# Widening the dispatched token rows of both expert layers to 576 bytes, with SBUF made up by moving three setup tensors into the early scope

A Trainium2 kernel in raw Bass, reviewed for correctness before it was run.

## The reference

~~~python
import numpy as np
import jax
import jax.numpy as jnp
def _softmax(x, axis=-1):
    return jax.nn.softmax(x, axis=axis)
def _gelu(x):
    return jax.nn.gelu(x, approximate=True)
def _silu(x):
    return jax.nn.silu(x)
def _sigmoid(x):
    return jax.nn.sigmoid(x)
def _layernorm(x, axis=-1, eps=1e-05):
    m = jnp.mean(x, axis=axis, keepdims=True)
    v = jnp.var(x, axis=axis, keepdims=True)
    return (x - m) / jnp.sqrt(v + eps)
def _scatter_add(tgt, idx, src, axis=0):
    return tgt.at[idx].add(src)
def _segment_sum(src, seg, n):
    return jax.ops.segment_sum(src, seg, n)
kernel_name = 'mk_adaln_ffn_d2_seqx_r8_23f270'
def setup_inputs(seed: int=0):
    np.random.seed(seed)
    _w = jnp.asarray
    def _rec_inputs():
        import jax
        import jax.numpy as jnp
        _rk = jax.random.key(seed)
        x = -0.0002919 + 1 * jax.random.normal(jax.random.fold_in(_rk, 1), (2, 512, 128), jnp.float32)
        _lenS = 512 - jax.random.randint(jax.random.fold_in(_rk, 7), (2,), 0, max(1, 512 // 4) + 1, jnp.int32)
        _lenS2 = 512 - jax.random.randint(jax.random.fold_in(_rk, 8), (2,), 0, max(1, 512 // 4) + 1, jnp.int32)
        cond_1024 = 0.0061147 + 1.02565 * jax.random.normal(jax.random.fold_in(_rk, 11), (2, 128), jnp.float32)
        _validS = jnp.arange(512)[None, :] < _lenS[:, None]
        _validS2 = jnp.arange(512)[None, :] < _lenS2[:, None]
        _causal = jnp.tril(jnp.ones((512, 512), dtype=bool))
        mask_Bx1x1xS_ff0 = jnp.where(jnp.ones((2, 1, 1, 512), dtype=bool), 0.0, -1000000000.0).astype(jnp.float32)
        return (x, cond_1024, mask_Bx1x1xS_ff0)
    x, cond_1024, mask_Bx1x1xS_ff0 = _rec_inputs()
    def _L0_cond_setup():
        import jax, jax.numpy as jnp
        import numpy as np
        EMBED = 128
        HEADS = 16
        HDIM = EMBED // HEADS
        MASK_OUT = -10000.0
        def _split_heads(t):
            B, T, _ = t.shape
            return t.reshape(B, T, HEADS, HDIM).transpose(0, 2, 1, 3)
        key = jax.random.key(seed)
        ks = jax.random.split(key, 12)
        B, S = (4, 1023)
        scale = 0.02
        return {'word_hidden_states': jax.random.normal(ks[0], (B, S, EMBED), jnp.float32), 'image_hidden_states': jax.random.normal(ks[1], (B, EMBED), jnp.float32), 'attention_mask': jnp.zeros((B, 1, 1, S), jnp.float32), 'c_attn_w': jax.random.normal(ks[2], (EMBED, 3 * EMBED), jnp.float32) * scale, 'c_attn_b': jnp.zeros((3 * EMBED,), jnp.float32), 'c_proj_w': jax.random.normal(ks[3], (EMBED, EMBED), jnp.float32) * scale, 'c_proj_b': jnp.zeros((EMBED,), jnp.float32), 'uk_w': jax.random.normal(ks[4], (EMBED, EMBED), jnp.float32) * scale, 'uk_b': jnp.zeros((EMBED,), jnp.float32), 'uv_w': jax.random.normal(ks[5], (EMBED, EMBED), jnp.float32) * scale, 'uv_b': jnp.zeros((EMBED,), jnp.float32)}
    _L0_cond_all = _L0_cond_setup()
    _L0_cond_in = {k: v for k, v in _L0_cond_all.items() if k in ('c_attn_w', 'c_attn_b', 'c_proj_w', 'c_proj_b', 'uk_w', 'uk_b', 'uv_w', 'uv_b')}
    del _L0_cond_all
    def _L0_ffn_setup():
        import jax, jax.numpy as jnp
        import numpy as np
        D_MODEL = 128
        D_HIDDEN = 512
        NUM_EXPERT = 8
        TOP_K = 2
        B, N = (1, 1024)
        def _expert_mlp(x, W1, b1, W2, b2, W3, b3):
            h = jax.nn.gelu(jnp.einsum('bnd,dh->bnh', x, W1) + b1, approximate=False)
            h = jax.nn.gelu(jnp.einsum('bnh,hk->bnk', h, W2) + b2, approximate=False)
            return jnp.einsum('bnh,hd->bnd', h, W3) + b3
        key = jax.random.key(seed)
        ks = jax.random.split(key, 8)
        s1 = 1.0 / np.sqrt(D_MODEL)
        s2 = 1.0 / np.sqrt(D_HIDDEN)
        return {'x': jax.random.normal(ks[0], (B, N, D_MODEL), jnp.float32), 'expert_tokens': jax.random.normal(ks[1], (NUM_EXPERT, D_MODEL), jnp.float32), 'W1': jax.random.normal(ks[2], (NUM_EXPERT, D_MODEL, D_HIDDEN), jnp.float32) * s1, 'b1': jnp.zeros((NUM_EXPERT, D_HIDDEN), jnp.float32), 'W2': jax.random.normal(ks[3], (NUM_EXPERT, D_HIDDEN, D_HIDDEN), jnp.float32) * s2, 'b2': jnp.zeros((NUM_EXPERT, D_HIDDEN), jnp.float32), 'W3': jax.random.normal(ks[4], (NUM_EXPERT, D_HIDDEN, D_MODEL), jnp.float32) * s2, 'b3': jnp.zeros((NUM_EXPERT, D_MODEL), jnp.float32)}
    _L0_ffn_all = _L0_ffn_setup()
    _L0_ffn_in = {k: v for k, v in _L0_ffn_all.items() if k in ('expert_tokens', 'W1', 'b1', 'W2', 'b2', 'W3', 'b3')}
    del _L0_ffn_all
    def _L1_cond_setup():
        import jax, jax.numpy as jnp
        import numpy as np
        import math
        IN_F = 128
        OUT_F = 128
        B = 16
        L = 512
        key = jax.random.key(seed)
        k1, k2, k3 = jax.random.split(key, 3)
        Efou = jax.random.normal(k1, (B, L, IN_F), dtype=jnp.float32)
        y = jax.random.normal(k2, (B, IN_F), dtype=jnp.float32)
        weight = jax.random.normal(k3, (1, OUT_F, IN_F, 1), dtype=jnp.float32)
        return {'Efou': Efou, 'y': y, 'weight': weight}
    _L1_cond_all = _L1_cond_setup()
    _L1_cond_in = {k: v for k, v in _L1_cond_all.items() if k in ('weight',)}
    del _L1_cond_all
    def _L1_ffn_setup():
        import jax, jax.numpy as jnp
        import numpy as np
        N_EXP = 8
        TOP_K = 2
        CAPACITY_FACTOR = 1.25
        key = jax.random.key(seed)
        ks = jax.random.split(key, 5)
        B, T, D = (4, 128, 128)
        H = 4 * D
        E = N_EXP
        x = jax.random.normal(ks[0], (B, T, D), jnp.float32)
        gate_w = jax.random.normal(ks[1], (D, E), jnp.float32) * 0.02
        c_fc = jax.random.normal(ks[2], (E, D, H), jnp.float32) * 0.02
        fc_bias = jnp.zeros((E, 1, H), jnp.float32)
        c_proj = jax.random.normal(ks[3], (E, H, D), jnp.float32) * 0.02
        proj_bias = jnp.zeros((E, 1, D), jnp.float32)
        return dict(x=x, gate_w=gate_w, c_fc=c_fc, fc_bias=fc_bias, c_proj=c_proj, proj_bias=proj_bias)
    _L1_ffn_all = _L1_ffn_setup()
    _L1_ffn_in = {k: v for k, v in _L1_ffn_all.items() if k in ('gate_w', 'c_fc', 'fc_bias', 'c_proj', 'proj_bias')}
    del _L1_ffn_all
    return {'x': x, 'cond_1024': cond_1024, 'mask_Bx1x1xS_ff0': mask_Bx1x1xS_ff0, 'L0_cond_c_attn_w': _L0_cond_in['c_attn_w'], 'L0_cond_c_attn_b': _L0_cond_in['c_attn_b'], 'L0_cond_c_proj_w': _L0_cond_in['c_proj_w'], 'L0_cond_c_proj_b': _L0_cond_in['c_proj_b'], 'L0_cond_uk_w': _L0_cond_in['uk_w'], 'L0_cond_uk_b': _L0_cond_in['uk_b'], 'L0_cond_uv_w': _L0_cond_in['uv_w'], 'L0_cond_uv_b': _L0_cond_in['uv_b'], 'L0_ffn_expert_tokens': _L0_ffn_in['expert_tokens'], 'L0_ffn_W1': _L0_ffn_in['W1'], 'L0_ffn_b1': _L0_ffn_in['b1'], 'L0_ffn_W2': _L0_ffn_in['W2'], 'L0_ffn_b2': _L0_ffn_in['b2'], 'L0_ffn_W3': _L0_ffn_in['W3'], 'L0_ffn_b3': _L0_ffn_in['b3'], 'L1_cond_weight': _L1_cond_in['weight'], 'L1_ffn_gate_w': _L1_ffn_in['gate_w'], 'L1_ffn_c_fc': _L1_ffn_in['c_fc'], 'L1_ffn_fc_bias': _L1_ffn_in['fc_bias'], 'L1_ffn_c_proj': _L1_ffn_in['c_proj'], 'L1_ffn_proj_bias': _L1_ffn_in['proj_bias']}
def reference(x, cond_1024, mask_Bx1x1xS_ff0, L0_cond_c_attn_w, L0_cond_c_attn_b, L0_cond_c_proj_w, L0_cond_c_proj_b, L0_cond_uk_w, L0_cond_uk_b, L0_cond_uv_w, L0_cond_uv_b, L0_ffn_expert_tokens, L0_ffn_W1, L0_ffn_b1, L0_ffn_W2, L0_ffn_b2, L0_ffn_W3, L0_ffn_b3, L1_cond_weight, L1_ffn_gate_w, L1_ffn_c_fc, L1_ffn_fc_bias, L1_ffn_c_proj, L1_ffn_proj_bias):
    import jax
    import jax.numpy as jnp
    def _L0_cond_ref(word_hidden_states, image_hidden_states, attention_mask, c_attn_w, c_attn_b, c_proj_w, c_proj_b, uk_w, uk_b, uv_w, uv_b):
        import jax, jax.numpy as jnp
        import numpy as np
        EMBED = 128
        HEADS = 16
        HDIM = EMBED // HEADS
        MASK_OUT = -10000.0
        def _split_heads(t):
            B, T, _ = t.shape
            return t.reshape(B, T, HEADS, HDIM).transpose(0, 2, 1, 3)
        B, S, _ = word_hidden_states.shape
        qkv = word_hidden_states @ c_attn_w + c_attn_b
        q_word, k_word, v_word = jnp.split(qkv, 3, axis=-1)
        img = image_hidden_states[:, None, :]
        k_img = img @ uk_w.T + uk_b
        v_img = img @ uv_w.T + uv_b
        k = jnp.concatenate([k_img, k_word], axis=1)
        v = jnp.concatenate([v_img, v_word], axis=1)
        q = _split_heads(q_word)
        k = _split_heads(k)
        v = _split_heads(v)
        scores = jnp.einsum('bhqd,bhkd->bhqk', q, k) / jnp.sqrt(jnp.float32(HDIM))
        qi = jnp.arange(S)[:, None]
        kj = jnp.arange(S + 1)[None, :]
        causal = kj <= qi + 1
        scores = jnp.where(causal[None, None], scores, jnp.float32(MASK_OUT))
        zero_col = jnp.zeros(attention_mask.shape[:-1] + (1,), attention_mask.dtype)
        mask = jnp.concatenate([zero_col, attention_mask], axis=-1)
        scores = scores + mask
        attn = jax.nn.softmax(scores, axis=-1)
        out = jnp.einsum('bhqk,bhkd->bhqd', attn, v)
        out = out.transpose(0, 2, 1, 3).reshape(B, S, EMBED)
        out = out @ c_proj_w + c_proj_b
        return out
    def _L0_ffn_ref(x, expert_tokens, W1, b1, W2, b2, W3, b3):
        import jax, jax.numpy as jnp
        import numpy as np
        D_MODEL = 128
        D_HIDDEN = 512
        NUM_EXPERT = 8
        TOP_K = 2
        B, N = (1, 1024)
        def _expert_mlp(x, W1, b1, W2, b2, W3, b3):
            h = jax.nn.gelu(jnp.einsum('bnd,dh->bnh', x, W1) + b1, approximate=False)
            h = jax.nn.gelu(jnp.einsum('bnh,hk->bnk', h, W2) + b2, approximate=False)
            return jnp.einsum('bnh,hd->bnd', h, W3) + b3
        scores = jnp.einsum('bnd,ed->bne', x, expert_tokens)
        _, topk_idx = jax.lax.top_k(scores, TOP_K)
        outputs = jnp.zeros_like(x)
        num_expert = W1.shape[0]
        for i in range(num_expert):
            w = jnp.mean((topk_idx == i).astype(x.dtype), axis=-1, keepdims=True)
            y = _expert_mlp(x, W1[i], b1[i], W2[i], b2[i], W3[i], b3[i])
            outputs = outputs + y * w
        return outputs
    def _L1_cond_ref(Efou, y, weight):
        import jax, jax.numpy as jnp
        import numpy as np
        import math
        IN_F = 128
        OUT_F = 128
        B = 16
        L = 512
        b, img_size, in_f = Efou.shape
        out_f = weight.shape[1]
        scale = 1.0 / math.sqrt(in_f)
        w = scale * weight[:, :, :, 0] * y[:, None, :]
        dnorm = jax.lax.rsqrt(jnp.sum(w * w, axis=2, keepdims=True) + 1e-08)
        w = w * dnorm
        E = Efou.reshape(b, in_f, img_size)
        x = jnp.einsum('boi,bil->bol', w, E)
        return x.reshape(b, img_size, out_f)
    def _L1_ffn_ref(x, gate_w, c_fc, fc_bias, c_proj, proj_bias):
        import jax, jax.numpy as jnp
        import numpy as np
        N_EXP = 8
        TOP_K = 2
        CAPACITY_FACTOR = 1.25
        B, T, D = x.shape
        n = B * T
        E, k = (N_EXP, TOP_K)
        cap = int(CAPACITY_FACTOR * n * k / E)
        xt = x.reshape(n, D)
        logits = xt @ gate_w
        top_logits, top_idx = jax.lax.top_k(logits, k)
        masked = jnp.full_like(logits, -jnp.inf)
        masked = masked.at[jnp.arange(n)[:, None], top_idx].set(top_logits)
        router_probs = jax.nn.softmax(masked, axis=-1)
        exp_mask = jax.nn.one_hot(top_idx, E, dtype=jnp.int32)
        exp_mask = jnp.transpose(exp_mask, (1, 0, 2))
        exp_rank = jnp.cumsum(exp_mask.reshape(k * n, E), axis=0) - 1
        exp_rank = exp_rank.reshape(k, n, E)
        exp_mask = exp_mask * (exp_rank < cap).astype(jnp.int32)
        used_capacity = jnp.sum(exp_mask, axis=(0, 1))
        exp_rank = jnp.sum(exp_mask * exp_rank, axis=-1)
        exp_weights = exp_mask.astype(x.dtype) * router_probs[None]
        rank_oh = jax.nn.one_hot(exp_rank, cap, dtype=x.dtype)
        cb_weight = jnp.einsum('kne,knc->nec', exp_weights, rank_oh)
        sec_mask = (cb_weight != 0).astype(x.dtype)
        exp_batches = jnp.einsum('nec,nd->ecd', sec_mask, xt)
        h = jnp.einsum('ecd,edh->ech', exp_batches, c_fc) + fc_bias
        h = jax.nn.gelu(h, approximate=False)
        exp_out = jnp.einsum('ech,ehd->ecd', h, c_proj) + proj_bias
        out = jnp.einsum('nec,ecd->nd', cb_weight, exp_out)
        return out.reshape(B, T, D)
    x = x + _L0_ffn_ref(_L0_cond_ref(x, cond_1024, mask_Bx1x1xS_ff0, L0_cond_c_attn_w, L0_cond_c_attn_b, L0_cond_c_proj_w, L0_cond_c_proj_b, L0_cond_uk_w, L0_cond_uk_b, L0_cond_uv_w, L0_cond_uv_b), L0_ffn_expert_tokens, L0_ffn_W1, L0_ffn_b1, L0_ffn_W2, L0_ffn_b2, L0_ffn_W3, L0_ffn_b3)
    x = x + _L1_ffn_ref(_L1_cond_ref(x, cond_1024, L1_cond_weight), L1_ffn_gate_w, L1_ffn_c_fc, L1_ffn_fc_bias, L1_ffn_c_proj, L1_ffn_proj_bias)
    return x
_drawn_inputs = setup_inputs
def setup_inputs(seed=0):
    import zlib
    import numpy as np
    out = dict(_drawn_inputs(seed))
    spreads = {'L0_cond_c_attn_b': (0.0, 0.615),
     'L0_cond_c_proj_b': (0.0, 0.1),
     'L0_cond_uk_b': (0.0, 0.8),
     'L0_cond_uv_b': (0.0, 0.8),
     'L0_ffn_b1': (0.0, 0.358),
     'L0_ffn_b2': (0.0, 0.1),
     'L0_ffn_b3': (0.0, 0.1),
     'L1_ffn_fc_bias': (0.0, 0.47),
     'L1_ffn_proj_bias': (0.0, 0.1)}
    factors = {'L0_cond_c_attn_w': 2.936, 'L0_cond_uk_w': 8.0, 'L0_cond_uv_w': 5.741, 'L0_ffn_W1': 2.865}
    for name, (base, spread) in spreads.items():
        noise = np.random.default_rng([zlib.crc32(name.encode()), seed]).standard_normal(out[name].shape)
        drawn = base * np.exp(spread * noise) if base else spread * noise
        out[name] = jnp.asarray(drawn.astype(out[name].dtype))
    for name, factor in factors.items():
        out[name] = (out[name] * factor).astype(out[name].dtype)
    return out
~~~

## The kernel before

This version passed the check below.

Parts that the change does not touch are left out, as marked.

~~~python
from contextlib import ExitStack
import concourse.bass as bass
from concourse import mybir
ALU = mybir.AluOpType
ACT = mybir.ActivationFunctionType
F32 = mybir.dt.float32
BF16 = mybir.dt.bfloat16
F16 = mybir.dt.float16
I32 = mybir.dt.int32
U32 = mybir.dt.uint32
AX_X = mybir.AxisListType.X
P = 128
B, S, D = 2, 512, 128
R = S // P
H, HD = 16, 8
G = 4
NG = H // G
KC = S // P
E = 8
HID = 512
HC = HID // P
SM_SCALE = float(HD) ** -0.5
MASKED = -30000.0
Q_PART = (0, 0, 0, 1, 1, 2)
K_PART = (0, 1, 2, 0, 1, 0)
ROWS = len(Q_PART) * HD
MASK_ROW = 64
MAX_ROW = 96
SLOTS = 4
ONES2 = 1.0 + 16256 / 2 ** 23
IMG = 32
LEAD = 7
GATHERED = 3
SLOTS0 = B * S
NB = (2 * B * S + E * (P - 1) + LEAD) // P
CAP = int(1.25 * B * S * 2 / E)
CT = -(-CAP // P)
LAST = CAP - (CT - 1) * P
CLEAR_RUN = 4
N_CLEAR0 = 4
N_CLEAR = 2
IN_UP = 16.0
W_UP = 128.0
DOWN = 1.0 / (IN_UP * W_UP)
PRODUCTS = ((0, 0), (0, 1), (1, 0))
W_TILES = HC * HC + 2 * HC
PAIRS = E // 2
W3_FIRST = HC + (PAIRS - 1) * HC
LAST_PAIR = W3_FIRST + HC
W_RING = 4
DUMP1 = E * CAP
EARLY = 2
PREPARED = 5
ROW_B1, ROW_B2, ROW_FC, ROW_QK, ROW_UK, ROW_PROJ, ROW_UV, ROW_ET, ROW_IMG = (
    0, E * HC, 2 * E * HC, 3 * E * HC, 3 * E * HC + 2, 3 * E * HC + 3, 3 * E * HC + 4,
    3 * E * HC + 5, 3 * E * HC + 5 + E)
N_ROWS = ROW_IMG + B
def score_units():
    out = []
    for kc in range(KC):
        heads = 1 if kc < 2 else kc if kc == 2 else 4
        out += [(kc, heads, j) for j in range(0, G, heads)]
    return out
UNITS = score_units()
NU = len(UNITS)
P_RING = 8
O_RING = 6
LAG = 2
def build(nc, x, cond, mask, attn_w, attn_b, proj_w, proj_b, uk_w, uk_b, uv_w, uv_b,
          et, W1, b1, W2, b2, W3, b3, l1w, gate_w, c_fc, fc_b, c_proj, pr_b, out):
    ctx = ExitStack()
    with ctx:
        def dram(name, shape, dt):
            return nc.dram_tensor(name, shape, dt).ap()
        def sem(name):
            return ctx.enter_context(nc.semaphore(name))
        q_rows_d = [dram(f"q_rows{b}", (ROWS, H, S), BF16) for b in range(B)]
        k_rows_d = [dram(f"k_rows{b}", (ROWS, H, IMG + S), BF16) for b in range(B)]
        FREE1 = 1 + 2 * B * S
        x0_d = dram("x0_slots", (E * SLOTS0, 2 * D + 2), F16)
        x1_d = dram("x1_slots", (DUMP1 + 2 * B * S, D + 1), F32)
        y0_d = dram("y0_rows", (FREE1, D), F32)
        y1_d = dram("y1_rows", (FREE1 + E * CT * P, D), F32)
        def sb(name, shape, dt=F32, stack=ctx):
            return stack.enter_context(nc.sbuf_tensor(name, shape, dt))
        with ExitStack() as pre:
            early = sb("early", [P, 4, H, 32], F32, pre)
            hsel, place, onec, vplace = (early[:, n] for n in range(4))
            k32 = sb("k32", [P, B, IMG + S], F32, pre)
            xT = sb("xT", [P, B, S], F32, pre)
            q32 = sb("q32", [P, B, S], F32, pre)
            part = sb("part", [P, 2 * B, 3, IMG + S], BF16, pre)
            wqkv = sb("wqkv", [P, 3 * D], F32, pre)
            wqk = sb("wqk", [P, 2, D], F32, pre)
            rows_own = sb("rows_own", [P, D], F32, pre)
            mask_sb = sb("mask_sb", [B, S], F32, pre)
            mres = sb("mres", [B, S], F32, pre)
            vb_bc = sb("vb_bc", [P, D], F32, pre)
            cond_bc = sb("cond_bc", [P, B, D], F32, pre)
            res = sb("res", [P, 2, IMG + S], F32, pre)
            lw_sb, sq_sb, uk_sb, uv_sb, ukT, uvT = (
                sb(n, [P, P], F32, pre)[:, :] for n in ("lw", "sq", "uk", "uv", "ukT", "uvT"))
        w2_sb = [[sb(f"w2_sb{k}{q}", [P, E * HID], F16) for q in range(2)] for k in range(HC)]
        zeros = w2_sb[HC - 1][1][:, 2 * 2 * HID:]
        w1_all = [sb(f"w1_sb{q}", [P, E * HID], F16) for q in range(2)]
        w1_sb = [[w1_all[q][:, m * E * P:(m + 1) * E * P] for q in range(2)] for m in range(HC)]
        w_ring = [sb(f"w_ring{n}", [P, E * P]) for n in range(W_RING)]
        x_sb = sb("x_sb", [P, B, R, D])
        sent = sb("sent", [P, B, 2, R, D + 1])
        ident = sb("ident", [P, P])
        identh = sb("identh", [P, P], F16)
        identb = sb("identb", [P, P], BF16)
        tri = sb("tri", [P, P], BF16)
        onesb = sb("onesb", [P, P], BF16)
        cols = sb("cols", [P, N_ROWS])
        gate_sb = sb("gate_sb", [P, E])
        wc_sb = sb("wc_sb", [P, B, P])
        wcT_sb = sb("wcT_sb", [P, B, P])
        iota_e = sb("iota_e", [P, R, E])
        base0 = sb("base0", [P, E])
        tcut = sb("tcut", [1, E, SLOTS0 // P])
        bidx = sb("bidx", [1, NB, E])
        warm = sb("warm", [P, 2])
        dump = sb("dump", [P, 2 * B * R])
        rank_d = sb("rank_d", [P, 2, B, R])
        lg = sb("lg", [P, B, R, E])
        free_row = sb("free_row", [P, E, CT])
        is_free = sb("is_free", [P, CT])
        top_v = sb("top_v", [P, B, R, 8])
        top_i = sb("top_i", [P, B, R, 8], U32)
# ... lines 131 to 145 left out
        sel = sb("sel", [P, B, R, E])
        slot_no = sb("slot_no", [P, CAP], F16)
        nbge = sb("nbge", [1, E, SLOTS0 // P])
        nblk = sb("nblk", [1, E])
        cumb = sb("cumb", [1, E])
        ended = sb("ended", [1, NB, E])
        endblk = sb("endblk", [1, NB, E])
        tabf = sb("tabf", [1, 5, NB])
        tab = sb("tab", [1, 2, NB], I32)
        with ExitStack() as at:
            p_ring = sb("p_ring", [P, P_RING, S], F32, at)
            o_sb = sb("o_sb", [P, O_RING, S], F32, at)
            onT = sb("onT", [P, R, P], F32, at)
            aT = sb("aT", [P, R, P], F32, at)
            pimg = sb("pimg", [P, 2, S], F32, at)
            mpart = sb("mpart", [B, 3, S], BF16, at)
            zero_row = sb("zero_row", [3, S], BF16, at)
            fill = sb("fill", [P, 3], F32, at)
            mrow = sb("mrow", [3 * G, 2, S], BF16, at)
            on_sb = sb("on_sb", [P, 2, H, HD], F32, at)
            mA = sb("mA", [P, B, KC, H], F32, at)
            qr = sb("qr", [P, SLOTS, G, S], BF16, at)
            kr = sb("kr", [P, SLOTS, G, IMG + S], BF16, at)
            rows_sb = sb("rows_sb", [P, D], F32, at)
            proj_sb = sb("proj_sb", [P, D], F32, at)
            nrm = sb("nrm", [P, B, 8], F32, at)
            causal_a = sb("causal_a", [P, P], BF16, at)
            hmask = sb("hmask", [P, H], F32, at)
            head_of = sb("head_of", [P, H], F32, at)
            v_sb = sb("v_sb", [P, B, KC, H, HD + 1], F32, at)
            vimg = sb("vimg", [P, B], F32, at)
            kimg_bd = sb("kimg_bd", [P, B, H], F32, at)
            vimg_bd = sb("vimg_bd", [P, B, H, 32], F32, at)
            simg = sb("simg", [P, B, KC, H], F32, at)
            negm = sb("negm", [P, KC, G], F32, at)
            mr = sb("mr", [P, KC, G], F32, at)
            mp = sb("mp", [P, KC, 3, G], BF16, at)
            rden = sb("rden", [P, H], F32, at)
        w3_sb = [[sb(f"w3_sb{k}{q}", [P, E * P], F16) for q in range(2)] for k in range(HC)]
        b3_sb = sb("b3_sb", [P, E * D])
        fc_sb = sb("fc_sb", [P, E, HID])
        cp_sb = sb("cp_sb", [P, E, HC, D])
        prb_sb = sb("prb_sb", [P, E, D])
        back = sb("back", [P, 2, B, R, D])
        early0 = back[:, :, :, :, :].rearrange("p k b r d -> p (k b r d)").bitcast(F16)
        onehot0 = early0[:, 0:GATHERED * B * R * P].rearrange("p (i q n) -> p i q n", i=GATHERED, q=B * R)
        xg_lead = early0[:, GATHERED * B * R * P:GATHERED * (B * R * P + 2 * D + 2)].rearrange(
            "p (i n) -> p i n", i=GATHERED)
        id_all = sb("id_all", [P, NB], I32)
        id_now = sb("id_now", [P, 2], I32)
        id1 = sb("id1", [P, E, CT], I32)
        xcT = sb("xcT", [P, B, R, P])
        with ExitStack() as f0:
            xg = sb("xg", [P, 2, 2 * D + 2], F16, f0)
            xgT = sb("xgT", [P, 2, 2, P], F16, f0)
            h32 = sb("h32", [P, 2, HID], F32, f0)
            z32 = sb("z32", [P, HID], F32, f0)
            h1 = sb("h1", [P, 2, 2, HID], F16, f0)
            h2 = sb("h2", [P, 2, 2, HID], F16, f0)
            y_sb = sb("y_sb", [P, 2, D], F32, f0)
        tg = sb("tg", [P, 2, CT, D + 1])
        tgT = sb("tgT", [P, 2, 2, CAP], F16)
        hT = sb("hT", [P, 2, 2, HC, CAP], F16)
        z_sb = [sb(f"z_sb{n}", [P, CT, D]) for n in range(2)]
        z_sb += [w1_sb[n][1].bitcast(F32)[:, 0:CT * D].rearrange("p (c d) -> p c d", c=CT) for n in range(2)]
        fc16, cp16 = ([t[:, :].rearrange("p (e n) -> p e n", e=E) for t in w2_sb[k]] for k in range(2))
        onehot = [t[:, 0:B * R * CAP].rearrange("p (q n) -> p q n", q=B * R)
                  for t in (w2_sb[2][1], w2_sb[3][1])]
        xc16 = [w2_sb[3][0][:, q * B * R * D:(q + 1) * B * R * D].rearrange("p (b n) -> p b n", b=B)
                for q in range(2)]
        tg_early = [w1_sb[e][0].bitcast(F32)[:, 0:CT * (D + 1)].rearrange("p (c d) -> p c d", c=CT)
                    for e in range(EARLY)]
        h1_32 = w2_sb[2][0][:, :].bitcast(F32)[:, 0:HC * CAP].rearrange("p (c n) -> p c n", c=HC)
        def sems(names):
            return [sem(n) for n in names.split()]
# ... lines 221 to 245 left out
        xg_in = [sem(f"xg_in{n}") for n in range(2)]
        lead_in, marked, id_copied = sems("lead_in marked id_copied")
        y_out = [sem(f"y_out{n}") for n in range(2)]
        back_in = [sem(f"back_in{n}") for n in range(B)]
# ... lines 250 to 298 left out
        for n in range(groups + LAG):
            first = a_pieces(n) if n < groups + 1 else []
            if n == groups:
                first = first + tail(0)
            schedule += merged(first, by_group[n - LAG] if n >= LAG else [])
        schedule += tail(1) + [("total",)]
        a_order = [p for p in schedule if p[0] not in ("s", "pv")]
        a_at = {p: i for i, p in enumerate(a_order)}
        pair = [ctx.enter_context(nc.psum_tensor(f"pair{n}", [P, 2, 512], F32)) for n in range(2)]
        single = [ctx.enter_context(nc.psum_tensor(f"bank{n}", [P, 512], F32)) for n in range(4, 8)]
        def bank(n):
            return pair[n // 2][:, n % 2, :] if n < 4 else single[n - 4][:, :]
        FC_BANKS = (2, 3, 6, 7)
        XC_BANKS = ((0, 1), (4, 5))
# ... lines 313 to 320 left out
        def chunk_of(w):
            n, k = divmod(w, NU)
            return n * KC + UNITS[k][0]
        def table(eng, row, first, n):
            _, values = nc.values_load_multi_w_load_instructions(
                tab[0:1, row, bass.ds(first, n)], engines=[eng], min_val=0,
                max_val=(E - 1) if row == 0 else E * SLOTS0 - P,
                skip_runtime_bounds_check_because="the table's values are clamped when it is made")
            return values
# ... lines 330 to 346 left out
        def _(sp):
            sp.dma_start(x_sb[:, :, :, :], x.rearrange("b (p r) d -> p b r d", r=R)).then_inc(x_in, 16)
            for at_row, n, src in (
# ... lines 350 to 357 left out
                    (ROW_IMG, B, cond)):
                sp.dma_start(rows_sb[at_row:at_row + n, :], src).then_inc(rows_in, 16)
            for to, source, signal in (
                    (vb_bc[:, :], attn_b[2 * D:3 * D].partition_broadcast(P), cond_in),
                    (mask_sb[:, :], mask.rearrange("b i j s -> (b i j) s"), mask_in),
# ... lines 363 to 366 left out
                    (gate_sb[:, :], gate_w, misc_in)):
                sp.dma_start(to, source).then_inc(signal, 16)
            def store_parts(b):
                for i in range(2):
                    n = 2 * b + i
                    rows = (k_rows_d if i else q_rows_d)[b].rearrange("(c d) h t -> (d h) c t", d=HD)
                    width = IMG + S if i else S
                    def store(first, last, m, copies):
                        src = part[:, n, m:m + last - first, 0:width] if copies == 1 else (
                            part[:, n, m:m + 1, 0:width].broadcast_to([P, copies, width]))
                        sp.dma_start(rows[:, first:last], src).then_inc(rows_out[n], 16)
                    sp.wait_ge(hi_ready, n + 1)
                    store(*((5, 6, 0, 1) if i else (0, 3, 0, 3)))
# ... lines 380 to 382 left out
                    store(*((0, 3, 0, 1) if i else (5, 6, 2, 1)))
            def load_mask(b, first, last, signal):
                for m in range(3):
                    sp.dma_start(kr[MASK_ROW + m:MASK_ROW + m + 1, first:last, :, IMG:].rearrange("p s j t -> p (s j) t"),
                                 mpart[b:b + 1, m:m + 1, :].broadcast_to([1, (last - first) * G, S])
                                 ).then_inc(signal, 16)
            def rows_stored(b):
                sp.wait_ge(rows_out[2 * b], 48)
# ... lines 391 to 405 left out
                    sp.dma_start(qr[MAX_ROW + m:MAX_ROW + m + 1, n % SLOTS], mrow[m * G:(m + 1) * G, n % 2, :]
                                 ).then_inc(max_in[n % SLOTS], 16)
            store_parts(0)
            sp.wait_ge(filled, 2)
            sp.wait_ge(trimmed, 1)
            sp.wait_ge(mask_ready, 1)
            load_mask(0, 0, SLOTS, masked)
            rows_stored(0)
            load_rows(0)
            load_rows(1)
            store_parts(1)
            load_rows(2)
            load_rows(3)
            rows_stored(1)
            for n in range(groups):
                store_max(n)
                if 0 < n and n + SLOTS - 1 < groups:
                    load_rows(n + SLOTS - 1)
            def load_block(i, first):
                s = i % 2
                sp.wait_ge(xgT_ready, i - 1)
                sp.dma_start(xg[:, s], x0_d[bass.ds(first, P), :]
                             ).then_inc(xg_in[s], 16)
            def collect(src, signals):
                by_token = src[1:FREE1].rearrange("(k b p r) d -> k b p r d", k=2, b=B, r=R)
                for b in range(B):
                    for k in range(2):
                        sp.dma_start(back[:, k, b], by_token[k, b]).then_inc(signals[b], 16)
            sp.wait_ge(a_done, a_at[("on", B - 1, R - 1)] + 1)
            sp.dma_start(b3_sb[:, :], b3.rearrange("e d -> (e d)").partition_broadcast(P)).then_inc(b3_in, 16)
            sp.wait_ge(a_used, len(a_order))
            sp.wait_ge(sent0, 16 * B * R * 2)
            for i in range(GATHERED, GATHERED + 2):
                load_block(i, i * SLOTS0)
            for i in range(GATHERED):
                sp.dma_start(xg_lead[:, i, :], x0_d[i * SLOTS0:i * SLOTS0 + P, :]).then_inc(lead_in, 16)
            for i in range(GATHERED + 2, LEAD):
                load_block(i, i * SLOTS0)
            sp.wait_ge(tab_ready, 1)
            for i in range(LEAD, NB):
                load_block(i, *table(mybir.EngineType.SP, 1, i, 1))
            for s in range(2):
                sp.wait_ge(y_out[s], 16 * ((NB - s + 1) // 2))
            collect(y0_d, back_in)
            def load_expert(e, to, signal):
                if e >= EARLY + 2:
                    sp.wait_ge(tgT_ready, e - 1)
                whole = e * CAP + (CT - 1) * P
                sp.dma_start(to[:, 0:CT - 1], x1_d[e * CAP:whole, :]
                             .rearrange("(c p) d -> p c d", p=P)).then_inc(signal, 16)
                sp.dma_start(to[0:LAST, CT - 1], x1_d[whole:whole + LAST, :]).then_inc(signal, 16)
            sp.wait_ge(sent1, 16 * B * R * 2)
            for e in (EARLY, EARLY + 1, *range(EARLY), *range(EARLY + 2, E)):
                if e < EARLY:
                    load_expert(e, tg_early[e], early_in)
                else:
                    load_expert(e, tg[:, e % 2], tg_in[e % 2])
            for s in range(4):
                sp.wait_ge(z_out[s], 16 * CT * (E // 4))
            collect(y1_d, back1_in)
            for b in range(B):
                sp.wait_ge(r_ready, b + 1)
                sp.dma_start(out[b].rearrange("(p r) d -> p r d", r=R), x_sb[:, b]).then_inc(out_sent, 16)
            sp.wait_ge(out_sent, 16 * B)
        @block.gpsimd
        def _(pool):
            step = stepper(pool, pool_step)
            step(pool.memset(fill[:, :], 0.0))
            step(pool.memset(fill[MASK_ROW:MASK_ROW + 3, 1:2], ONES2))
            pool.memset(fill[MAX_ROW:MAX_ROW + 3, 2:3], ONES2).then_inc(fill_ready, 1)
            pool.wait_ge(fill_ready, 1)
            step(pool.memset(ident[:, :], 0.0))
            pool.affine_select(out=ident[:, :], in_=ident[:, :], compare_op=ALU.not_equal, fill=1.0, base=0,
                               pattern=[[-1, P]], channel_multiplier=1).then_inc(ident_ready, 1)
            for t, v in ((identb, 0.0), (identh, 0.0), (causal_a, 0.0), (tri, 1.0),
                         (onesb, 1.0), (hmask, 1.0)):
                last = pool.memset(t[:, :], v)
            pool.memset(zero_row[:, :], 0.0)
# ... lines 484 to 488 left out
            pool.affine_select(out=causal_a[:, :], in_=causal_a[:, :], compare_op=ALU.is_ge, fill=MASKED,
                               base=0, pattern=[[-1, P]], channel_multiplier=1)
            pool.affine_select(out=tri[:, :], in_=tri[:, :], compare_op=ALU.is_ge, fill=0.0, base=-1,
                               pattern=[[1, P]], channel_multiplier=-1)
            step(pool.affine_select(out=hmask[:, :], in_=hmask[:, :], compare_op=ALU.is_ge, fill=0.0,
                                    base=0, pattern=[[-HD, H]], channel_multiplier=1))
            step(pool.affine_select(out=hmask[:, :], in_=hmask[:, :], compare_op=ALU.is_ge, fill=0.0,
                                    base=HD - 1, pattern=[[HD, H]], channel_multiplier=-1))
            pool.tensor_copy(hsel[:, :, 0], hmask[:, :])
            pool.affine_select(out=place[:, :, 0:HD], in_=place[:, :, 0:HD], compare_op=ALU.not_equal,
                               fill=1.0, base=0, pattern=[[-HD, H], [-1, HD]], channel_multiplier=1)
            at_one = onec[:, :, HD].rearrange("p (g j) -> p g j", j=G)
            pool.affine_select(out=at_one, in_=at_one, compare_op=ALU.not_equal, fill=1.0, base=0,
                               pattern=[[0, NG], [-32, G]], channel_multiplier=1)
            any_f = {"allow_small_or_imprecise_dtypes": True}
            pool.iota(slot_no[:, :], [[1, CAP]], base=1, channel_multiplier=0, **any_f)
            pool.iota(iota_e[:, :, :], [[0, R], [1, E]], base=0, channel_multiplier=0, **any_f)
            pool.iota(base0[:, :], [[SLOTS0, E]], base=0, channel_multiplier=0, **any_f)
            step(pool.iota(tcut[:, :, :], [[0, E], [P, SLOTS0 // P]], base=0, channel_multiplier=0, **any_f))
            pool.memset(tcut[:, 0:LEAD, 0], float(2 * B * S))
            pool.iota(bidx[:, :, :], [[1, NB], [0, E]], base=-LEAD, channel_multiplier=0, **any_f)
            for b in range(B):
                for k in range(2):
                    pool.iota(sent[:, b, k].bitcast(I32)[:, :, D], [[1, R]], base=1 + (k * B + b) * S,
                              channel_multiplier=R)
            pool.iota(free_row[:, :, :], [[CT * P, E], [P, CT]], base=FREE1, channel_multiplier=1, **any_f)
            pool.iota(dump[:, :], [[P, 2 * B * R]], base=DUMP1, channel_multiplier=1, **any_f).then_inc(consts, 1)
            pool.wait_ge(mask_in, 16)
            step(pool.tensor_copy(mpart[:, 0, :], mask_sb[:, :]))
            step(pool.tensor_tensor(mres[:, :], mask_sb[:, :], mpart[:, 0, :], ALU.subtract))
            step(pool.tensor_copy(mpart[:, 1, :], mres[:, :]))
            pool.tensor_tensor(mpart[:, 2, :], mres[:, :], mpart[:, 1, :], ALU.subtract).then_inc(mask_ready, 1)
            pool.wait_ge(filled, 2)
            pool.memset(kr[MAX_ROW:MAX_ROW + 3, :, :, 1:IMG], 0.0).then_inc(trimmed, 1)
            def load_weights(n):
                if n >= W_RING:
                    pool.wait_ge(w_lo, n - W_RING + 1)
                source = w_tile(n)[0]
                pool.dma_start(w_ring[n % W_RING][:, :].rearrange("p (e n) -> p e n", e=source.shape[1]), source
                               ).then_inc(w_in[n % W_RING], 16)
            pool.wait_ge(qk_in[1], 32)
            for n in range(W_RING):
                load_weights(n)
            x0_clear = x0_d.rearrange("(h p n w) c -> h p n (w c)", h=N_CLEAR0, p=P, w=CLEAR_RUN)
            run = CLEAR_RUN * (2 * D + 2)
            def cut(n, k):
                v, w = s_index(n, k), p_index(n, k)
                kc, heads, _ = UNITS[k - 1]
                width = S - kc * P
                probs = p_ring[:, w % P_RING, 0:heads * width].rearrange("p (h t) -> p h t", h=heads)[:, :, 0:P]
                pool.wait_ge(exp_done, v + 1)
                pool.affine_select(out=probs, in_=probs, compare_op=ALU.is_ge, fill=0.0, base=0,
                                   pattern=[[0, heads], [1, P]], channel_multiplier=-1).then_inc(cut_ready, 1)
            for piece in schedule:
                if piece[0] != "s" or piece[2] == 0:
                    continue
                _, n, k = piece
                for tile in range(W_RING, W3_FIRST):
                    if load_at[tile - W_RING] == s_index(n, k):
                        load_weights(tile)
                        if tile < W_RING + N_CLEAR0:
                            pool.dma_start(x0_clear[tile - W_RING], zeros[:, 0:run].rearrange("p (o c) -> p o c", o=1)
                                           .broadcast_to([P, x0_clear.shape[2], run])).then_inc(zero0_out, 16)
                cut(n, k)
            def dispatch(b, k, slots, dst, signal):
                for r in range(R):
                    row = sent[:, b, k, r, :]
                    pool.indirect_dma_start(
                        dst, bass.IndirectOffsetOnAxis(ap=slots[:, k, b, r:r + 1], axis=0),
                        row.bitcast(F16) if dst is x0_d else row, None).then_inc(signal, 16)
            for n in range(W3_FIRST, LAST_PAIR):
                load_weights(n)
# ... lines 561 to 563 left out
            for k in range(2):
                dispatch(0, k, slot0, x0_d, sent0)
            load_weights(LAST_PAIR)
            pool.wait_ge(slot_ready, 2)
            for k in range(2):
                dispatch(1, k, slot0, x0_d, sent0)
            load_weights(LAST_PAIR + 1)
            for i in range(NB):
# ... lines 572 to 584 left out
                if i == 0:
                    pool.wait_ge(lead_in, 16 * GATHERED)
                pool.wait_ge(y_ready, i + 1)
                ids = id_now[:, i % 2:i % 2 + 1] if i >= GATHERED - 1 else xg_lead[:, i, 2 * D:].bitcast(I32)
                pool.indirect_dma_start(
                    y0_d, bass.IndirectOffsetOnAxis(ap=ids, axis=0),
                    y_sb[:, i % 2, :], None).then_inc(y_out[i % 2], 16)
            for n in range(2 * B):
                k, b = divmod(n, B)
                if n < 2:
                    pool.wait_ge(xc_ready, 2 * (n + 1))
                    pool.wait_ge(slot1_ready, n + 1)
                dispatch(b, k, slot1, x1_d, sent1)
            for e in range(E):
                pool.wait_ge(z_ready, e + 1)
                if e < EARLY:
                    pool.wait_ge(id_ready, e + 1)
                for c in range(CT):
                    k = P if c < CT - 1 else LAST
                    pool.indirect_dma_start(
                        y1_d, bass.IndirectOffsetOnAxis(ap=id1[0:k, e, c:c + 1], axis=0),
                        z_sb[e % 4][0:k, c, :], None).then_inc(z_out[e % 4], 16)
        @block.scalar
        def _(act):
# ... lines 609 to 612 left out
            for t, col in ((qr, 1), (kr, 2)):
# ... lines 614 to 616 left out
                if col == 1:
# ... lines 618 to 621 left out
                    own = slice(ROW_QK, ROW_UK + 1)
                    act.copy(rows_own[own, :].rearrange("p (d h) -> p d h", h=H), by_dim(rows_sb[own, :])
                             ).then_inc(own_ready, 1)
            x1_clear = x1_d[0:DUMP1].rearrange("(p n w) d -> p n (w d)", p=P, n=4)
            y1_clear = y1_d[1:FREE1].rearrange("(p n w) d -> p n (w d)", p=P, n=2)
            act.wait_ge(zeroed, 1)
# ... lines 628 to 670 left out
            for n in range(W3_FIRST, LAST_PAIR):
                high_part(n)
            def hidden_units(i, e, got, to, bias_row, done):
                for c in range(HC):
                    ins = act.activation(to[:, c * P:(c + 1) * P], got[:, c * P:(c + 1) * P], ACT.Gelu,
                                         bias=cols[:, bass.ds(e * HC + (bias_row + c), 1)], scale=DOWN)
                ins.then_inc(done, 1)
            def gelu1(i, e):
# ... lines 679 to 710 left out
            for b in range(B):
# ... lines 712 to 714 left out
                for k in range(2):
                    act.copy(sent[:, b, k, :, 0:D],
                             bank(XC_BANKS[b][0]).rearrange("p (r d) -> p r d", d=D)
                             ).then_inc(xc_ready, 1)
                act.activation(xc16[0][:, b], bank(XC_BANKS[b][0]), ACT.Copy, scale=IN_UP).then_inc(xc_hi, 1)
            for e in range(EARLY):
                act.wait_ge(early_done, 2 * e + 1)
                if e >= 2:
                    act.wait_ge(fc_done, (e - 1) * HC)
                act.copy(tgT[:, e % 2, 0, :], bank(0)[:, 0:CAP]).then_inc(tgT_hi, 1)
            act.wait_ge(dl_ready, 1)
            act.activation(th[:, :, :], dl[:, :, :], ACT.Tanh, scale=0.5).then_inc(th_ready, 1)
            for e in range(E):
                for c in range(HC):
                    act.wait_ge(fc_done, e * HC + c + 1)
                    if e and c % 2 == 0:
                        act.wait_ge(hT_ready, 2 * e - 1 + c // 2)
                    act.activation(h1_32[:, c, :], bank(FC_BANKS[c])[:, 0:CAP], ACT.Gelu,
                                   bias=cols[:, ROW_FC + e * HC + c:ROW_FC + e * HC + c + 1], scale=DOWN
                                   ).then_inc(hid_done, 1)
# ... lines 735 to 748 left out
        def _(pe):
# ... lines 750 to 757 left out
            pe.wait_ge(uk_in, 32)
            tr(bank(2)[:, 0:N_ROWS], rows_sb[0:N_ROWS, :], ident[0:N_ROWS, 0:N_ROWS])
            own = slice(ROW_QK, ROW_UK + 1)
            pe.wait_ge(own_ready, 1)
# ... lines 762 to 806 left out
            def score(n, t, hp):
# ... lines 808 to 812 left out
                for i in range(2):
                    j = 2 * hp + i
                    to = a_bank(("score", n, t, hp))[:, i, :]
                    mm(to[:, 0:n_keys], qr[:, n % SLOTS, j, t * P:(t + 1) * P],
                       kr[:, n % SLOTS, j, IMG:IMG + n_keys], start=True, stop=False)
                    ins = mm(to[:, t * P:n_keys], identb[:, :], causal_a[:, :], start=False, stop=True)
                return ins
            def second_scores(n, k):
                v = s_index(n, k)
                to = bank(4 + v % 3)
                if v >= 3:
                    pe.wait_ge(exp_done, v - 2)
                if k == 0:
                    pe.wait_ge(max_in[n % SLOTS], 48 * (n // SLOTS + 1))
                    for j in range(G):
                        ins = mm(to[32 * j:32 * (j + 1), :], kr[:, n % SLOTS, j, 0:IMG], qr[:, n % SLOTS, j, :],
                                 start=True, stop=True, tile_position=(0, 32 * j))
                    return ins
                kc, heads, j0 = UNITS[k - 1]
                width = S - kc * P
                for i in range(heads):
                    ins = mm(to[:, i * width:(i + 1) * width],
                             kr[:, n % SLOTS, j0 + i, IMG + kc * P:IMG + (kc + 1) * P],
                             qr[:, n % SLOTS, j0 + i, kc * P:], start=True, stop=True, skip_group_check=True)
# ... lines 837 to 856 left out
            for piece in schedule:
# ... lines 858 to 864 left out
                if a_at[piece] >= 2:
                    pe.wait_ge(a_used, a_at[piece] - 1)
                to = a_bank(piece)[:, 0, :]
                if kind == "score":
                    ins = score(*arg)
                elif kind == "maxT":
                    pe.wait_ge(m_parts, arg[0] + 1)
                    to = to.bitcast(BF16)
                    for t in range(KC):
                        ins = tr(to[0:3 * G, t * P:(t + 1) * P], mp[:, t, :, :].rearrange("p m h -> p (m h)"),
                                 identb[:, :])
                elif kind == "on":
                    b, r = arg
                    pe.wait_ge(o_ready, (b + 1) * NG)
                    for g in range(NG):
                        ins = tr(to[:, g * P:(g + 1) * P], o_sb[:, (b * NG + g) % O_RING, r::R], ident[:, :])
                elif kind == "onT":
                    b, r = arg
                    pe.wait_ge(a_used, a_at[("on", b, r)] + 1)
                    ins = tr(to[:, 0:P], on_sb[:, r % 2].rearrange("p h d -> p (h d)"), ident[:, :])
                elif kind == "aT":
                    b, = arg
                    pe.wait_ge(misc_in, 32)
                    pe.wait_ge(a_used, a_at[("onT", b, R - 1)] + 1)
                    ins = mm(to, proj_sb[:, :], onT[:, :, :].rearrange("p r q -> p (r q)"), start=True, stop=True)
                elif kind == "a":
                    b, = arg
                    pe.wait_ge(a_used, a_at[("aT", b)] + 1)
                    for r in range(R):
                        ins = tr(to[:, r * P:(r + 1) * P], aT[:, r, :], ident[:, :])
                elif kind == "route":
                    b, = arg
                    pe.wait_ge(a_used, a_at[("aT", b)] + 1)
                    for r in range(R):
                        ins = mm(to[:, r * E:(r + 1) * E], aT[:, r, :], cols[:, ROW_ET:ROW_ET + E],
                                 start=True, stop=True)
                elif kind == "count":
                    b, = arg
                    pe.wait_ge(cnt_ready, b + 1)
                    ins = mm(to[:, 0:E], tri[:, :], cntb[:, 0, b, :], start=True, stop=(b == 0))
                    for b_ in range(b):
                        ins = mm(to[:, 0:E], onesb[:, :], cntb[:, 0, b_, :], start=False, stop=(b_ == b - 1))
# ... lines 907 to 1076 left out
        def _(dve):
# ... lines 1078 to 1169 left out
            def low_part(n):
# ... lines 1171 to 1175 left out
                dve.scalar_tensor_tensor(out=lo, in0=w_ring[n % W_RING][:, :], scalar=W_UP, in1=hi,
                                         op0=ALU.mult, op1=ALU.subtract).then_inc(w_lo, 1)
            def maxima(n, first, last):
                b, g = divmod(n, NG)
                mine = slice(g * G, (g + 1) * G)
# ... lines 1181 to 1383 left out
            for i in range(NB):
                if i == GATHERED - 1:
                    dve.wait_ge(lead_in, 16 * GATHERED)
                    copy(id_all[:, i:i + 1], xg_lead[:, i, 2 * D:].bitcast(I32)).then_inc(id_copied, 1)
                    dve.wait_ge(id_copied, 1)
                copy_z(i)
# ... lines 1390 to 1422 left out
            def choices(b):
# ... lines 1424 to 1428 left out
                copy(cntb[:, :, b, :], cnt[:, :, b, :]).then_inc(cnt1_ready, 1)
            def slots(first, last, got):
                n = last - first
                sets = "p k b r e -> p (k b) r e"
# ... lines 1433 to 1468 left out
            def copy_low(e):
                dve.wait_ge(early_done, 2 * e + 2)
                dve.wait_ge(tgT_hi, e + 1)
                if e >= 2:
                    dve.wait_ge(fc_done, (e - 1) * HC)
                copy(tgT[:, e % 2, 1, :], bank(1)[:, 0:CAP]).then_inc(tgT_ready, 1)
            def result_rows(e, ids):
                step(ts(is_free[:, :], ids, 0.0, None, ALU.is_equal))
# ... lines 1477 to 1494 left out
            def add_bias(e):
                dve.wait_ge(z_done, e + 1)
                if e >= 4:
                    dve.wait_ge(z_out[e % 4], 16 * CT * (e // 4))
                got = bank(4 + e % 2)
                dve.scalar_tensor_tensor(out=z_sb[e % 4][:, 0:CT - 1, :],
# ... lines 1501 to 1554 left out
_INS = ['x', 'cond_1024', 'mask_Bx1x1xS_ff0', 'L0_cond_c_attn_w', 'L0_cond_c_attn_b', 'L0_cond_c_proj_w',
# ... lines 1556 to 1559 left out
_OUTS = [((B, S, D), 'float32')]
def kernel(**inputs):
# ... lines 1562 to 1567 left out
    for name in _INS:
        a = _np.ascontiguousarray(inputs[name])
        arrays[f"in_{name}_dram"] = a
        args.append(nc.dram_tensor(f"in_{name}_dram", a.shape, _mybir.dt.from_np(a.dtype), kind="ExternalInput").ap())
    for i, (shape, dtype) in enumerate(_OUTS):
        dt = _mybir.dt.from_np(_np.dtype(dtype))
        args.append(nc.dram_tensor(f"out_{i}_dram", shape, dt, kind="ExternalOutput").ap())
# ... lines 1575 to 1578 left out
~~~

## The change

Both expert layers scatter token rows of 512 data bytes plus a 4-byte id into DRAM slot tables. The change pads each row to 576 bytes in `x0_d`, `x1_d` and the SBUF staging tensor `sent`, so that rows have a regular pitch, while readers still fetch only the first 516 bytes. The padding is zeroed once on GpSimd. To pay for the larger `sent`, `rows_sb`, `hmask` and `head_of` move from the attention scope to the `pre` scope, whose bytes the W2 tiles later take over.

~~~diff
--- before.py
+++ after.py
@@ -48,8 +48,11 @@
 W3_FIRST = HC + (PAIRS - 1) * HC
 LAST_PAIR = W3_FIRST + HC
 W_RING = 4
 DUMP1 = E * CAP
+ROW_BYTES = 576
+ROW16 = ROW_BYTES // 2
+ROW32 = ROW_BYTES // 4
 EARLY = 2
 PREPARED = 5
 ROW_B1, ROW_B2, ROW_FC, ROW_QK, ROW_UK, ROW_PROJ, ROW_UV, ROW_ET, ROW_IMG = (
     0, E * HC, 2 * E * HC, 3 * E * HC, 3 * E * HC + 2, 3 * E * HC + 3, 3 * E * HC + 4,
@@ -76,10 +79,10 @@
             return ctx.enter_context(nc.semaphore(name))
         q_rows_d = [dram(f"q_rows{b}", (ROWS, H, S), BF16) for b in range(B)]
         k_rows_d = [dram(f"k_rows{b}", (ROWS, H, IMG + S), BF16) for b in range(B)]
         FREE1 = 1 + 2 * B * S
-        x0_d = dram("x0_slots", (E * SLOTS0, 2 * D + 2), F16)
-        x1_d = dram("x1_slots", (DUMP1 + 2 * B * S, D + 1), F32)
+        x0_d = dram("x0_slots", (E * SLOTS0, ROW16), F16)
+        x1_d = dram("x1_slots", (DUMP1 + 2 * B * S, ROW32), F32)
         y0_d = dram("y0_rows", (FREE1, D), F32)
         y1_d = dram("y1_rows", (FREE1 + E * CT * P, D), F32)
         def sb(name, shape, dt=F32, stack=ctx):
             return stack.enter_context(nc.sbuf_tensor(name, shape, dt))
@@ -92,8 +95,11 @@
             part = sb("part", [P, 2 * B, 3, IMG + S], BF16, pre)
             wqkv = sb("wqkv", [P, 3 * D], F32, pre)
             wqk = sb("wqk", [P, 2, D], F32, pre)
             rows_own = sb("rows_own", [P, D], F32, pre)
+            head_of = sb("head_of", [P, H], F32, pre)
+            hmask = sb("hmask", [P, H], F32, pre)
+            rows_sb = sb("rows_sb", [P, D], F32, pre)
             mask_sb = sb("mask_sb", [B, S], F32, pre)
             mres = sb("mres", [B, S], F32, pre)
             vb_bc = sb("vb_bc", [P, D], F32, pre)
             cond_bc = sb("cond_bc", [P, B, D], F32, pre)
@@ -105,9 +111,9 @@
         w1_all = [sb(f"w1_sb{q}", [P, E * HID], F16) for q in range(2)]
         w1_sb = [[w1_all[q][:, m * E * P:(m + 1) * E * P] for q in range(2)] for m in range(HC)]
         w_ring = [sb(f"w_ring{n}", [P, E * P]) for n in range(W_RING)]
         x_sb = sb("x_sb", [P, B, R, D])
-        sent = sb("sent", [P, B, 2, R, D + 1])
+        sent = sb("sent", [P, B, 2, R, ROW32])
         ident = sb("ident", [P, P])
         identh = sb("identh", [P, P], F16)
         identb = sb("identb", [P, P], BF16)
         tri = sb("tri", [P, P], BF16)
@@ -165,14 +171,11 @@
             on_sb = sb("on_sb", [P, 2, H, HD], F32, at)
             mA = sb("mA", [P, B, KC, H], F32, at)
             qr = sb("qr", [P, SLOTS, G, S], BF16, at)
             kr = sb("kr", [P, SLOTS, G, IMG + S], BF16, at)
-            rows_sb = sb("rows_sb", [P, D], F32, at)
             proj_sb = sb("proj_sb", [P, D], F32, at)
             nrm = sb("nrm", [P, B, 8], F32, at)
             causal_a = sb("causal_a", [P, P], BF16, at)
-            hmask = sb("hmask", [P, H], F32, at)
-            head_of = sb("head_of", [P, H], F32, at)
             v_sb = sb("v_sb", [P, B, KC, H, HD + 1], F32, at)
             vimg = sb("vimg", [P, B], F32, at)
             kimg_bd = sb("kimg_bd", [P, B, H], F32, at)
             vimg_bd = sb("vimg_bd", [P, B, H, 32], F32, at)
@@ -423,9 +426,9 @@
                     load_rows(n + SLOTS - 1)
             def load_block(i, first):
                 s = i % 2
                 sp.wait_ge(xgT_ready, i - 1)
-                sp.dma_start(xg[:, s], x0_d[bass.ds(first, P), :]
+                sp.dma_start(xg[:, s], x0_d[bass.ds(first, P), 0:2 * D + 2]
                              ).then_inc(xg_in[s], 16)
             def collect(src, signals):
                 by_token = src[1:FREE1].rearrange("(k b p r) d -> k b p r d", k=2, b=B, r=R)
                 for b in range(B):
@@ -437,9 +440,9 @@
             sp.wait_ge(sent0, 16 * B * R * 2)
             for i in range(GATHERED, GATHERED + 2):
                 load_block(i, i * SLOTS0)
             for i in range(GATHERED):
-                sp.dma_start(xg_lead[:, i, :], x0_d[i * SLOTS0:i * SLOTS0 + P, :]).then_inc(lead_in, 16)
+                sp.dma_start(xg_lead[:, i, :], x0_d[i * SLOTS0:i * SLOTS0 + P, 0:2 * D + 2]).then_inc(lead_in, 16)
             for i in range(GATHERED + 2, LEAD):
                 load_block(i, i * SLOTS0)
             sp.wait_ge(tab_ready, 1)
             for i in range(LEAD, NB):
@@ -450,11 +453,11 @@
             def load_expert(e, to, signal):
                 if e >= EARLY + 2:
                     sp.wait_ge(tgT_ready, e - 1)
                 whole = e * CAP + (CT - 1) * P
-                sp.dma_start(to[:, 0:CT - 1], x1_d[e * CAP:whole, :]
+                sp.dma_start(to[:, 0:CT - 1], x1_d[e * CAP:whole, 0:D + 1]
                              .rearrange("(c p) d -> p c d", p=P)).then_inc(signal, 16)
-                sp.dma_start(to[0:LAST, CT - 1], x1_d[whole:whole + LAST, :]).then_inc(signal, 16)
+                sp.dma_start(to[0:LAST, CT - 1], x1_d[whole:whole + LAST, 0:D + 1]).then_inc(signal, 16)
             sp.wait_ge(sent1, 16 * B * R * 2)
             for e in (EARLY, EARLY + 1, *range(EARLY), *range(EARLY + 2, E)):
                 if e < EARLY:
                     load_expert(e, tg_early[e], early_in)
@@ -506,8 +509,9 @@
             pool.iota(base0[:, :], [[SLOTS0, E]], base=0, channel_multiplier=0, **any_f)
             step(pool.iota(tcut[:, :, :], [[0, E], [P, SLOTS0 // P]], base=0, channel_multiplier=0, **any_f))
             pool.memset(tcut[:, 0:LEAD, 0], float(2 * B * S))
             pool.iota(bidx[:, :, :], [[1, NB], [0, E]], base=-LEAD, channel_multiplier=0, **any_f)
+            pool.memset(sent[:, :, :, :, D + 1:], 0.0)
             for b in range(B):
                 for k in range(2):
                     pool.iota(sent[:, b, k].bitcast(I32)[:, :, D], [[1, R]], base=1 + (k * B + b) * S,
                               channel_multiplier=R)
@@ -529,9 +533,9 @@
             pool.wait_ge(qk_in[1], 32)
             for n in range(W_RING):
                 load_weights(n)
             x0_clear = x0_d.rearrange("(h p n w) c -> h p n (w c)", h=N_CLEAR0, p=P, w=CLEAR_RUN)
-            run = CLEAR_RUN * (2 * D + 2)
+            run = CLEAR_RUN * ROW16
             def cut(n, k):
                 v, w = s_index(n, k), p_index(n, k)
                 kc, heads, _ = UNITS[k - 1]
                 width = S - kc * P
~~~

## The check

The check is the build for the chip, then a run in the instruction-level simulator with its race detector on. The run must end, and the outputs must be finite and agree with the reference within bounds. The ways it can end:

A. it passes
B. a data race: two accesses to the same memory (SBUF, PSUM or DRAM) that nothing orders, a PSUM bank conflict among them
C. a semaphore race: a wait that different increments can meet, or an increment or clear that is not ordered with a wait and can change what the wait sees
D. deadlock or hang: instructions wait on each other for ever, whether the build finds the cycle, the simulator stops, or the run times out
E. NaN or inf turns up in an output or on the way
F. wrong values: finite, but they differ from the reference by more than the check allows
G. a read of memory that was never written or still holds another tile's data, or an access out of bounds
H. the build refuses the kernel: no space, an operand or instruction that the hardware rules do not allow, or a check of the builder such as low-precision accumulation
I. the chip stops the program with an error

## The review, before the run

**Row layout.** `ROW16` is 288 and `ROW32` is 144. `row.bitcast(F16)` on a `[P, 144]` row gives 288 columns, which matches `x0_d`; the raw row matches `x1_d`. The id stays in f32 column D, which is f16 columns 256 and 257. `load_block`, `xg_lead` and `load_expert` now slice `0:2 * D + 2` or `0:D + 1`, so they still match `xg`, `xg_lead`, `tg` and `tg_early`. The `(c p) d -> p c d` split works with a row pitch of 144.

**Clears.** `x0_clear` has n = 8192/(4·128·4) = 4 and a run of 4·288 = 1152 f16. `zeros` has 2048, so the run fits. `x1_clear` has w = 2560/512 = 5, so 720 f32 or 2880 of the 4096 zero bytes. Its use is not shown. It is safe if it takes its width from the AP, which is likely because `y1_clear` needs 1024.

**Padding initialisation.** `pool.memset(sent[:, :, :, :, D + 1:], 0.0)` is disjoint from the id iota and from the data writes to `0:D`. It precedes the `consts` increment on the same engine, as the id iotas do. The dispatches run far later, after `slot_ready`. The memset has four free dimensions, within the ISA's 4-D operand layout.

**Aliasing, the main risk.** `pre` grows from 49920 to 50560 bytes, still inside the 65536 bytes of `w2_sb`. Each W2 tile is 8192 bytes, written in 2048-byte expert pairs.
- `head_of`, `hmask` and `rows_sb` fall at offsets 4096 to 4736 of `w2_sb[2][0]`, in pair 2, which is written around tile 14, deep in attention. `rows_sb` is read by the setup transpose and the `rows_own` copy, and `hmask` by the `hsel` copy. The visible uses are all setup. `hsel` and `q32` sit in regions overwritten earlier, so related setup work must already be complete by then.
- `mres` now spills 640 bytes into pair 0 of `w2_sb[2][1]`. Its last read increments `mask_ready`; SP waits for that before `load_rows(1)`; Pool waits `qk_in[1], 32` before any weight load. Every high or low part therefore follows.
- `uv` now reaches pair 0 of `w2_sb[3][0]`. It is transposed before `uvT` is written, and `uvT` already lay in that pair in the passing version, so the same chain covers it.
- `vb_bc` and `ukT` stay in already protected pairs. `cond_bc`, `res`, `lw`, `sq` and `uk` stay or move to later pairs.
- `zeros` starts at byte 61440, clear of `pre`.

**SBUF space.** `sent` grows by 960 bytes per partition (8256 to 9216). The attention scope shrinks by 640, from about 89504 to 88864. The later scope is about 88832. The peak rises by about 320 bytes. The visible persistent tensors plus attention came to about 209.8 kB before. The Trainium skill's SBUF page gives about 208 KiB (212992 bytes) usable, which leaves about 3.2 kB for the unshown tensors and the extra 320. This is tight. Moving two 64-byte tensors suggests a total fitted to the limit.

**Semaphores.** No counts change. Each DMA still increments by 16, the number of dispatches and loads is the same, and the new memset is not stepped. No new deadlock or semaphore race appears.

**Numerics.** Expert inputs and ids are unchanged, and the padding is never read back. Row indices scale with the new pitch through the APs.

**Least trust.** The relocated `hmask` and `head_of`, whose DVE uses, if any, are not shown: a use late in attention would read overwritten bytes. SBUF capacity comes next. The visible dependencies favour both being safe.

A 0.78, B 0.07, C 0.01, D 0.01, E 0.01, F 0.02, G 0.02, H 0.07, I 0.01

Forecast: A

## The result

The version passed the check. It also gave the right result on a Trainium2 chip.

## An earlier try

An earlier version of this change read memory that it had not written, or went out of bounds:

~~~text
RuntimeError: Attempt to read data for sbuf tensor sent (id: 43) accessed memory that's partially uninitialized
~~~

From that version to this one:

~~~diff
--- before.py
+++ after.py
@@ -504,18 +504,19 @@
             pool.affine_select(out=at_one, in_=at_one, compare_op=ALU.not_equal, fill=1.0, base=0,
                                pattern=[[0, NG], [-32, G]], channel_multiplier=1)
             any_f = {"allow_small_or_imprecise_dtypes": True}
             pool.iota(slot_no[:, :], [[1, CAP]], base=1, channel_multiplier=0, **any_f)
             pool.iota(iota_e[:, :, :], [[0, R], [1, E]], base=0, channel_multiplier=0, **any_f)
             pool.iota(base0[:, :], [[SLOTS0, E]], base=0, channel_multiplier=0, **any_f)
             step(pool.iota(tcut[:, :, :], [[0, E], [P, SLOTS0 // P]], base=0, channel_multiplier=0, **any_f))
             pool.memset(tcut[:, 0:LEAD, 0], float(2 * B * S))
             pool.iota(bidx[:, :, :], [[1, NB], [0, E]], base=-LEAD, channel_multiplier=0, **any_f)
+            pool.memset(sent[:, :, :, :, D + 1:], 0.0)
             for b in range(B):
                 for k in range(2):
                     pool.iota(sent[:, b, k].bitcast(I32)[:, :, D], [[1, R]], base=1 + (k * B + b) * S,
                               channel_multiplier=R)
             pool.iota(free_row[:, :, :], [[CT * P, E], [P, CT]], base=FREE1, channel_multiplier=1, **any_f)
             pool.iota(dump[:, :], [[P, 2 * B * R]], base=DUMP1, channel_multiplier=1, **any_f).then_inc(consts, 1)
             pool.wait_ge(mask_in, 16)
             step(pool.tensor_copy(mpart[:, 0, :], mask_sb[:, :]))
             step(pool.tensor_tensor(mres[:, :], mask_sb[:, :], mpart[:, 0, :], ALU.subtract))
~~~

## Which parts matter

Each of these was run through the same check:

- the change without its part at lines 173 to 427 (from `hmask = sb("hmask", [P, H], F32, at)`) of the kernel before: was refused by the build ("ValueError: Tensor name 'hmask' already used (TensorDebugInfo(tensor_name='hmask', format='NC', shape=VecI64([128, 16]))) /   line 1581, in kernel: build(nc, *args) /   line 178, in build: hmask = sb("hmask", [P, H], F32, at)")
- the change without its part at lines 441 to 456 (from `sp.dma_start(xg_lead[:, i, :], x0_d[i * SLOTS0:i * SLOTS0 + P, :]).the`) of the kernel before: was refused by the build ("AssertionError: in_.size() = 36864, out.size() = 33024 in_.shape = (128, 288), out.shape = (128, 258) /   line 1579, in kernel: build(nc, *args) /   line 349, in build: @block.sync")
- the change without its part at lines 510 to 533 (from `for b in range(B):`) of the kernel before: was refused by the build ("AssertionError: in_.size() = 528384, out.size() = 589824 in_.shape = (128, 4, 1032), out.shape = (128, 4, 1152) /   line 1578, in kernel: build(nc, *args) /   line 473, in build: @block.gpsimd")

## Why

**The padding is written.** `sent` now has 144 f32 columns per row.
- The data copy writes `sent[:, b, k, :, 0:D]` and the iota writes column D. That leaves columns 129 to 143, or 60 bytes, with no writer of their own.
- `dispatch` takes `row = sent[:, b, k, r, :]`, the whole row, so the scatter reads those columns.
- The new line `pool.memset(sent[:, :, :, :, D + 1:], 0.0)` fills exactly them, in all 16 rows of each partition.

The earlier try decides this point. Without that one line it stopped with "Attempt to read data for sbuf tensor sent (id: 43) accessed memory that's partially uninitialized". The message does not name the reader; among the lines printed, only `dispatch` reads whole rows.

**The memset precedes the scatter.** It stands on GpSimd before the iota that does `.then_inc(consts, 1)`, and far before any `dispatch`. By the Trainium skill's GPSIMD page, an instruction completes only when all eight cores have finished, and a core takes the next instruction after its own share of the last. So `consts` also covers the memset. The wait that consumes `consts` is among the lines left out; the race detector found nothing.

**Readers and clears follow the pitch.**
- `load_block`, the `xg_lead` load and both loads of `load_expert` cut rows back to 258 f16 or 129 f32, so `xg`, `xg_lead`, `tg` and `tg_early` keep their shapes.
- Leaving one group of these slices out was refused: "in_.size() = 36864, out.size() = 33024", that is 128·288 against 128·258.
- `run = CLEAR_RUN * ROW16` is 4·288 = 1152, within the 2048 f16 of `zeros`. With the old 4·258 = 1032 the build refused "in_.shape = (128, 4, 1032), out.shape = (128, 4, 1152)".
- That run also drops the memset, but the build stopped on shape first, so only the earlier try shows what the memset is for.
- `x1_clear` needs 5·144 = 720 f32 per run. Its use is left out and unchanged, yet it was accepted, so its source must adapt to the new width.

**The id stays in place.** f32 column D is f16 columns 256 and 257, and `xg_lead[:, i, 2 * D:].bitcast(I32)` still reads them.

**The moved tensors.** `head_of`, `hmask` and `rows_sb` now occupy bytes 36864 to 37504 of the `pre` area, which are bytes 4096 to 4736 of `w2_sb[2][0]`.
- They must be dead before W2 is written there. Their visible uses are all setup, the `hsel` copy, the copy into `rows_own` and the transpose of `rows_sb` among them; no printed line reads `head_of`.
- `mres` moves 640 bytes over the end of `w2_sb[2][0]`. Its last reader increments `mask_ready`, SP waits for that before `load_rows(1)`, and Pool waits `pool.wait_ge(qk_in[1], 32)` before it loads any weights; the increment of `qk_in[1]` is among the lines left out.
- A late reader of a moved tensor would have raced with the W2 conversion or, if ordered after it, read W2's bytes (not run).

**Space.** `sent` grows by 16·15·4 = 960 bytes per partition and the move takes 640 out of the attention scope. The build accepted the result.

**Not settled.** The run that kept the old declarations failed on "Tensor name 'hmask' already used". It therefore says nothing about space or about the new overlap. Whether the kernel would still fit without the move was not run. The `hsel` copy of `hmask` stands on Pool before any weight load. For `rows_sb`, `head_of` and any unshown read of `hmask`, what orders the last reads before the W2 writes lies at least partly in lines left out; the clean pass and the right result on the chip are the evidence for it.

## On a chip

The result states that this version also gave the right result on a Trainium2 chip, so the simulator pass leaves little open for that run. The stop over the unwritten padding comes from the simulator's tracking of written memory; no printed reader takes the padding back from DRAM, so the code suggests that the earlier try would have given the same values on a chip (not run).

## The review in hindsight

The forecast was right. The deciding step was the "Padding initialisation" paragraph: it noted that the new memset is disjoint from the id iota and from the data writes to `0:D`, and that it precedes the `consts` increment. It did not say so, but the three together cover the row, and the memset is exactly what the earlier try lacked.

The width checks (288 f16 columns, a run of 1152, the sliced readers) agree with the shapes in the builder's refusals. The offsets given for the moved tensors, the spill of `mres` and the part of `uv` that reaches `w2_sb[3][0]` come out the same when the sizes are added again.

One of the statements that rest only partly on printed lines is that the region is "written around tile 14, deep in attention". `W3_FIRST = HC + (PAIRS - 1) * HC` and the loop `for tile in range(W_RING, W3_FIRST)` fit it, with 4 + 2·4 + 2 = 14, but `w_tile` and `load_at` are in lines left out, so this was an estimate and could not close the question for `hmask`, `head_of` and `rows_sb`. The review did say that `hmask` and `head_of` deserve the least trust, and kept 0.07 each for a race and a refusal over space.

## What to carry to other kernels

When a row is widened with padding, list the writers of every column and compare them with what the widest reader takes. A scatter of the whole row reads the padding even if nobody uses it later, and the simulator refuses unwritten bytes. Then follow the new pitch through every load and clear: here a missed slice and an old run length showed as a size mismatch at build, but a use whose other side takes its size from the new shape would not show that way. When tensors change scope to make room, recompute the offsets of everything allocated after them, since the bytes they share with later tensors move too.
